# A change to a kernel

A Trainium2 kernel in Tile for eight cores. Each change is traced through the code before it is run; then its result is given, and at the end why.

## The inputs

From the reference program:

~~~python
kernel_name = 'mk_decoder_postln_d1_seqx_r4_97d4a1'
~~~

The reference program's inputs, by name, type and shape, before any split over the cores:

~~~text
x: bfloat16 [32, 128, 1024]
ctx_4096: bfloat16 [32, 128, 1024]
L0_attn_wq: bfloat16 [1024, 1024]
L0_attn_wk: bfloat16 [256, 1024]
L0_attn_wv: bfloat16 [256, 1024]
L0_attn_wo: bfloat16 [1024, 1024]
L0_xattn_weight: bfloat16 [128, 128, 3]
L0_ffn_A: bfloat16 [8, 16, 1024]
L0_ffn_B: bfloat16 [8, 1024, 16]
L0_ffn_Wr: bfloat16 [8, 1024]
L0_ffn_br: bfloat16 [8]
~~~

## The kernel

This version passes the check below.

~~~python
import math
import ml_dtypes
import numpy as np
from concourse import bass, mybir
from concourse.libnrt import PhysicalAddress, logical_to_physical_core_id
from concourse.kernels.custom_comms.operand import get_peer_info
B8 = ("core_a", "core_b", "hbm")
BF = mybir.dt.bfloat16
F32 = mybir.dt.float32
I32 = mybir.dt.int32
ACT = mybir.ActivationFunctionType
ALU = mybir.AluOpType
AX = mybir.AxisListType
ENG = mybir.EngineType
NB = 4
D = 1024
LN_EPS = 1e-5
COS_EPS = 1e-8
SCALE = 1.0 / math.sqrt(32.0)
HUGE = 3e38
SAFE = 1e30
def input_shard_spec():
    return {"x": (B8, None, None), "ctx_4096": (B8, None, None)}
def phys_of(logical):
    return PhysicalAddress.from_phys(logical_to_physical_core_id(logical))
def host_tables():
    ident = np.eye(128, dtype=np.float32)
    rot = np.zeros((128, 128), np.float32)
    for h in range(4):
        for d in range(16):
            rot[h * 32 + d, h * 32 + d + 16] = -1.0
            rot[h * 32 + d + 16, h * 32 + d] = 1.0
    up = np.arange(128)[None, :] >= np.arange(128)[:, None]
    mask_kq = np.where(up, HUGE, 0.0).astype(np.float32)
    mask_qk = np.where(up.T, HUGE, -HUGE).astype(np.float32)
    onehot = np.zeros((128, 64), np.float32)
    onehot[:, 31] = 1.0
    ones = np.ones((128, 128), np.float32)
    bf = np.concatenate([ident, rot.T, rot, mask_kq, mask_qk, ones, onehot], axis=1)
    inv = 1.0 / 10000.0 ** (np.arange(0, 32, 2, dtype=np.float32) / 32)
    fr = np.arange(128, dtype=np.float32)[:, None] * inv[None, :]
    emb = np.concatenate([fr, fr], axis=-1).T
    cs = np.concatenate([np.tile(np.cos(emb), (4, 1)), np.tile(np.sin(emb), (4, 1))], axis=1)
    return np.ascontiguousarray(bf.astype(ml_dtypes.bfloat16)), np.ascontiguousarray(cs.astype(np.float32))
def kernel(tc, ins, outs):
    nc = tc.nc
    x, ctx = ins["x"], ins["ctx_4096"]
    wq, wk, wv, wo = (ins["L0_attn_w" + s] for s in "qkvo")
    xw = ins["L0_xattn_weight"]
    fA, fB, fW, fb = (ins["L0_ffn_" + s] for s in ("A", "B", "Wr", "br"))
    out = outs[0]
    nc.scalar.preload_act_table_set("natural_log_exp_and_others")
    bf_np, cs_np = host_tables()
    bf_dram = nc.inline_tensor(bf_np, name="tab_bf")
    cs_dram = nc.inline_tensor(cs_np, name="tab_cs")
    with (
        tc.sbuf_pool(name="keep", bufs=1) as keep,
        tc.sbuf_pool(name="work", bufs=1) as work,
        tc.sbuf_pool(name="tiny", bufs=4) as tiny,
        tc.tile_pool(name="dram", bufs=1, space=bass.MemoryType.DRAM) as dram,
        tc.psum_pool(name="ps", bufs=1) as ps,
    ):
        def small(name):
            return ps.tile([128, 512], F32, tag="y", bufs=4, name=name)
        def smallb(name):
            return ps.tile([128, 8, 128], BF, tag="y", bufs=4, name=name)
        gath = dram.tile([NB, 7, 128, D], BF, name="gath")
        wr16 = dram.tile([16, D], BF, name="wr16")
        rnd = dram.tile([NB * D + 1], F32, name="rnd")
        simd = dram.tile([2, NB * D + 4], BF, name="simd")
        x_sb = keep.tile([128, NB, D], BF, name="x_sb")
        xT = keep.tile([128, 8, 512], BF, name="xT")
        wkT = keep.tile([128, 8, 256], BF, name="wkT")
        wvT = keep.tile([128, 8, 256], BF, name="wvT")
        wqT = keep.tile([128, 8, 2, 4, 128], BF, name="wqT")
        woT = keep.tile([128, 2, 4, D], BF, name="woT")
        wqN = [keep.tile([128, 8, 512], BF, name=f"wqN{c}") for c in range(2)]
        kT = keep.tile([128, 2, 2, 512], BF, name="kT")
        V = keep.tile([128, NB, 256], BF, name="V")
        t1 = keep.tile([128, 2, 4, 512], BF, name="t1")
        t2 = keep.tile([128, 2, 4, 512], BF, name="t2")
        attnT = keep.tile([128, 2, 4, 512], BF, name="attnT")
        S = keep.tile([128, 3, NB, D], BF, name="S")
        AT = keep.tile([128, 8, 144], BF, name="AT")
        Bt = keep.tile([128, 128, 8], BF, name="Bt")
        Wc = keep.tile([128, 3, 128], BF, name="Wc")
        brow = keep.tile([1, 8], BF, name="brow")
        tb = keep.tile([128, 832], BF, name="tb")
        cs = keep.tile([128, 256], F32, name="cs")
        epsln = keep.tile([128, 1], F32, name="epsln")
        acc = keep.tile([128, NB, 8], F32, name="acc")
        flag = keep.tile([1, NB], I32, name="flag")
        x1 = [keep.tile([128, D], BF, name=f"x1_{b}") for b in range(NB)]
        x2 = [keep.tile([128, D], BF, name=f"x2_{b}") for b in range(NB)]
        ot = [keep.tile([128, D], BF, name=f"ot_{b}") for b in range(NB)]
        loT = [keep.tile([128, 128], BF, name=f"loT_{b}") for b in range(NB)]
        ident, rotT, rot, mask_kq, mask_qk, ones = (tb[:, i * 128:(i + 1) * 128] for i in range(6))
        onehot = tb[:, 768:832]
        cosb = cs[:, 0:128].unsqueeze(1).to_broadcast([128, 4, 128])
        sinb = cs[:, 128:256].unsqueeze(1).to_broadcast([128, 4, 128])
        def v4(ap):
            return ap.rearrange("p (b s) -> p b s", b=4)
        def bsl(b):
            return slice(b * 128, (b + 1) * 128)
        nc.scalar.dma_start(out=cs[:], in_=cs_dram[:, :])
        nc.sync.dma_start(out=tb[:], in_=bf_dram[:, :])
        for b in range(NB):
            nc.sync.dma_start(out=x_sb[:, b, :], in_=x[b, :, :])
        for c in range(2):
            nc.sync.dma_start_transpose(wkT[:, :, bsl(c)], wk[bsl(c), :])
        def load_wq(c):
            for r in range(4):
                nc.sync.dma_start_transpose(wqN[c][:, :, bsl(r)], wq[bsl(c * 4 + r), :])
        load_wq(0)
        for c in range(2):
            nc.sync.dma_start_transpose(wvT[:, :, bsl(c)], wv[bsl(c), :])
        e = [work.tile([128, D], BF, tag="g", bufs=7, name=f"cx{b}") for b in range(NB)]
        for b in range(NB):
            nc.sync.dma_start(out=e[b][:], in_=ctx[b, :, :])
        load_wq(1)
        for t in range(8):
            nc.sync.dma_start_transpose(woT[:, :, :, bsl(t)].rearrange("p c r o -> p (c r) o"), wo[bsl(t), :])
        xwn = work.tile([128, 128, 3], BF, name="xwn")
        nc.sync.dma_start(out=xwn[:], in_=xw[:, :, :])
        nc.sync.dma_start(out=brow[:], in_=fb[:].unsqueeze(0))
        for i in range(2):
            nc.sync.dma_start(out=wr16[i * 8:(i + 1) * 8, :], in_=fW[:, :])
        bn = work.tile([128, 8, 8, 16], BF, name="bn")
        nc.sync.dma_start(out=bn[:].rearrange("p h o r -> p h (o r)"),
                          in_=fB[:, :, :].rearrange("h (p o) r -> p h (o r)", o=8))
        nc.sync.dma_start_transpose(AT[:, :, 0:128], fA[:, :, :].rearrange("h r d -> (h r) d"))
        nc.sync.dma_start_transpose(AT[:, :, 128:144], wr16[:, :])
        nc.vector.memset(epsln[:], LN_EPS)
        for b in range(NB):
            p = smallb("xp")
            for i in range(8):
                nc.tensor.transpose(p[:, i, :], x_sb[:, b, bsl(i)], ident)
            (nc.scalar.copy if b % 2 else nc.vector.tensor_copy)(xT[:, :, bsl(b)], p[:])
        kps = []
        for c in range(2):
            p = small("kp")
            for i in range(8):
                nc.tensor.matmul(p[:], wkT[:, i, bsl(c)], xT[:, i, :], start=(i == 0), stop=(i == 7))
            kc = work.tile([128, 512], BF, tag="kc", bufs=2, name="kc")
            ks = work.tile([128, 512], BF, tag="ks", bufs=2, name="ks")
            nc.vector.tensor_mul(v4(kc[:]), v4(p[:]), cosb)
            nc.vector.tensor_mul(v4(ks[:]), v4(p[:]), sinb)
            kps.append((kc, ks))
        for c in range(2):
            kc, ks = kps[c]
            p1, p2 = small("k1"), small("k2")
            nc.tensor.matmul(p1[:], ident, kc[:], start=True, stop=False)
            nc.tensor.matmul(p1[:], rotT, ks[:], start=False, stop=True)
            nc.scalar.copy(kT[:, 0, c, :], p1[:])
            nc.tensor.matmul(p2[:], rot, kc[:], start=True, stop=False)
            nc.tensor.matmul(p2[:], ident, ks[:], start=False, stop=True)
            nc.scalar.copy(kT[:, 1, c, :], p2[:])
        def v_proj():
            for b in range(NB):
                p = small("vp")
                for i in range(8):
                    nc.tensor.matmul(p[:, 0:256], xT[:, i, bsl(b)], wvT[:, i, :], start=(i == 0), stop=(i == 7))
                nc.scalar.copy(V[:, b, :], p[:, 0:256])
        def q_proj(c, g):
            p = small("qp")
            for i in range(8):
                nc.tensor.matmul(p[:], wqT[:, i, c, g, :], xT[:, i, :], start=(i == 0), stop=(i == 7))
            nc.vector.tensor_mul(v4(t1[:, c, g, :]), v4(p[:]), cosb)
            nc.vector.tensor_mul(v4(t2[:, c, g, :]), v4(p[:]), sinb)
        def q_perm(c):
            for r in range(4):
                nc.vector.tensor_copy(wqT[:, :, c, :, r * 32:(r + 1) * 32],
                                      wqN[c][:, :, bsl(r)].rearrange("p i (g d) -> p i g d", g=4))
        q_perm(0)
        for g in range(4):
            q_proj(0, g)
        v_proj()
        def attention(c, b):
            bs = bsl(b)
            for h in range(2):
                sc = ps.tile([128, 2, 512], F32, tag="sc", name="sc")
                for v, t in ((0, t1), (1, t2)):
                    for j in range(2):
                        r = h * 2 + j
                        rs = slice(r * 32, (r + 1) * 32)
                        nc.tensor.matmul(sc[:, j, :].rearrange("p (g q) -> p g q", g=4),
                                         kT[rs, v, c, bs], t[rs, c, :, bs], start=(v == 0), stop=(v == 1))
                P = work.tile([128, 2, 4, 128], BF, tag="P", bufs=4, name="P")
                Pv = P[:].rearrange("p r g q -> p (r g) q")
                nc.scalar.activation(P[:].rearrange("p r g q -> p r (g q)"), sc[:], ACT.Exp, scale=SCALE,
                                     accum_out=acc[:, b, c * 4 + h:c * 4 + h + 1])
                nc.gpsimd.affine_select(out=Pv, in_=Pv, pattern=[[0, 8], [1, 128]], compare_op=ALU.is_ge,
                                        fill=0.0, base=0, channel_multiplier=-1)
                ol = ps.tile([128, 2, 2, 128], F32, tag="ol", bufs=2, name="ol")
                for u in range(2):
                    for j in range(2):
                        hv = (c * 4 + h * 2 + j) * 32
                        lhs = ones[:, 0:32] if u else V[:, b, hv:hv + 32]
                        for g in range(4):
                            nc.tensor.matmul(ol[g * 32:(g + 1) * 32, u, j, :], lhs, P[:, j, g, :],
                                             start=True, stop=True)
                lr = work.tile([128, 2, 128], F32, tag="lr", bufs=2, name="lr")
                nc.scalar.activation(lr[:], ol[:, 1], ACT.Ln)
                rr = work.tile([128, 2, 128], F32, tag="rr", bufs=2, name="rr")
                nc.scalar.activation(rr[:], lr[:], ACT.Exp, scale=-1.0, accum_out=acc[:, b, c * 4 + 2 + h:c * 4 + 3 + h])
                nc.vector.tensor_mul(attnT[:, c, h * 2:h * 2 + 2, bs], ol[:, 0], rr[:])
        def attention_true_max(c, b):
            bs = bsl(b)
            ol = small("olm")
            for r in range(4):
                rs = slice(r * 32, (r + 1) * 32)
                hv = (c * 4 + r) * 32
                s = small("sm")
                for g in range(4):
                    for v, t in ((0, t1), (1, t2)):
                        nc.tensor.matmul(s[:, bsl(g)], t[rs, c, g, bs], kT[rs, v, c, bs], start=(v == 0), stop=(v == 1))
                sm = work.tile([128, 4, 128], F32, tag="sm", name="sm")
                nc.vector.tensor_tensor(sm[:], v4(s[:]), mask_qk.unsqueeze(1).to_broadcast([128, 4, 128]), ALU.min)
                m = tiny.tile([128, 4], F32, tag="m", name="m")
                nc.vector.tensor_reduce(m[:], sm[:], axis=AX.X, op=ALU.max)
                nm = tiny.tile([128, 4], F32, tag="nmx", name="nmx")
                nc.vector.tensor_scalar(nm[:], m[:], -SCALE, None, ALU.mult)
                pm = work.tile([128, 4, 128], BF, tag="P", bufs=4, name="pm")
                z = tiny.tile([128, 4], F32, tag="zx", name="zx")
                for g in range(4):
                    nc.scalar.activation(pm[:, g, :], sm[:, g, :], ACT.Exp, bias=nm[:, g:g + 1], scale=SCALE,
                                         accum_out=z[:, g:g + 1])
                rz = tiny.tile([128, 4], F32, tag="rzx", name="rzx")
                nc.vector.reciprocal(rz[:], z[:])
                nc.vector.tensor_mul(pm[:], pm[:], rz[:].unsqueeze(2).to_broadcast([128, 4, 128]))
                pt = smallb("pt")
                for g in range(4):
                    nc.tensor.transpose(pt[:, g, :], pm[:, g, :], ident)
                pts = work.tile([128, 512], BF, tag="ks", bufs=2, name="pts")
                nc.vector.tensor_copy(v4(pts[:]), pt[:, 0:4, :])
                for g in range(4):
                    nc.tensor.matmul(ol[g * 32:(g + 1) * 32, bsl(r)], V[:, b, hv:hv + 32], pts[:, bsl(g)],
                                     start=True, stop=True)
            nc.vector.tensor_copy(attnT[:, c, :, bs], v4(ol[:]))
        def layernorm(y, dst):
            st = tiny.tile([128, 2, 6], F32, tag="st", name="st")
            for h in range(2):
                nc.vector.bn_stats(st[:, h, :], y[h][:])
            mv = tiny.tile([128, 2], F32, tag="mv", name="mv")
            nc.vector.bn_aggr(mv[:], st[:])
            lv = tiny.tile([128, 1], F32, tag="lv", name="lv")
            nc.scalar.activation(lv[:], mv[:, 1:2], ACT.Ln, bias=epsln[:])
            rs = tiny.tile([128, 1], F32, tag="rs", name="rs")
            nc.scalar.activation(rs[:], lv[:], ACT.Exp, scale=-0.5)
            nb = tiny.tile([128, 1], F32, tag="nb", name="nb")
            nc.vector.tensor_scalar(dst[:, 0:512], y[0][:], mv[:, 0:1], rs[:], ALU.subtract, ALU.mult)
            nc.gpsimd.tensor_scalar(nb[:], mv[:, 0:1], rs[:], -1.0, ALU.mult, ALU.mult)
            nc.scalar.activation(dst[:, 512:1024], y[1][:], ACT.Identity, bias=nb[:], scale=rs[:])
        def stage_a(b):
            y = [small("y1a"), small("y1b")]
            for h in range(2):
                hs = slice(h * 512, (h + 1) * 512)
                nc.tensor.matmul(y[h][:], ident, x_sb[:, b, hs], start=True, stop=False)
                for i in range(8):
                    nc.tensor.matmul(y[h][:], attnT[:, i // 4, i % 4, bsl(b)], woT[:, i // 4, i % 4, hs],
                                     start=False, stop=(i == 7))
            layernorm(y, x1[b])
        def stage_b(b):
            g = [work.tile([128, D], BF, tag="g", bufs=7, name=f"g{k}") for k in range(3)]
            for k in (1, 0, 2):
                nc.vector.tensor_mul(g[k][:], x1[b][:], S[:, k, b, :])
            y = [small("y2a"), small("y2b")]
            for h in range(2):
                hs = slice(h * 512, (h + 1) * 512)
                nc.tensor.matmul(y[h][:], ident, x1[b][:, hs], start=True, stop=False)
                nc.tensor.matmul(y[h][:], Wc[:, 1, :], g[1][:, hs], start=False, stop=False)
                a0 = 1 if h == 0 else 0
                nc.tensor.matmul(y[h][:, a0:512], Wc[:, 0, :], g[0][:, h * 512 + a0 - 1:h * 512 + 511],
                                 start=False, stop=False)
                a1 = 512 if h == 0 else 511
                nc.tensor.matmul(y[h][:, 0:a1], Wc[:, 2, :], g[2][:, h * 512 + 1:h * 512 + 1 + a1],
                                 start=False, stop=True)
            layernorm(y, x2[b])
        def stage_c1(b):
            p = smallb("x2p")
            for i in range(8):
                nc.tensor.transpose(p[:, i, :], x2[b][:, bsl(i)], ident)
            x2T = work.tile([128, D], BF, tag="g", bufs=7, name="x2T")
            nc.vector.tensor_copy(x2T[:].rearrange("p (i s) -> p i s", i=8), p[:])
            f = small("f1")
            for i in range(8):
                nc.tensor.matmul(f[:, 0:136], x2T[:, bsl(i)], AT[:, i, 0:136], start=(i == 0), stop=False)
            nc.tensor.matmul(f[:, 128:136], ones[0:1, :], brow[:], start=False, stop=True)
            nm = tiny.tile([128, 1], F32, tag="nm", name="nm")
            nc.vector.tensor_reduce(nm[:], f[:, 128:136], axis=AX.X, op=ALU.max, negate=True)
            ex = tiny.tile([128, 8], F32, tag="ex", name="ex")
            z = tiny.tile([128, 1], F32, tag="z", name="z")
            nc.scalar.activation(ex[:], f[:, 128:136], ACT.Exp, bias=nm[:], accum_out=z[:])
            rz = tiny.tile([128, 1], F32, tag="rz", name="rz")
            nc.vector.reciprocal(rz[:], z[:])
            sx = tiny.tile([128, 8], F32, tag="sx", name="sx")
            nc.vector.tensor_scalar(sx[:], ex[:], rz[:], 16.0, ALU.mult, ALU.mult)
            lo_ = work.tile([128, 8, 16], BF, tag="lo", bufs=2, name="lo")
            nc.vector.tensor_mul(lo_[:], f[:, 0:128].rearrange("p (h r) -> p h r", h=8),
                                 sx[:].unsqueeze(2).to_broadcast([128, 8, 16]))
            p = smallb("lop")
            nc.tensor.transpose(p[:, 0, :], lo_[:].rearrange("p h r -> p (h r)"), ident)
            nc.vector.tensor_copy(loT[b][:], p[:, 0, :])
        def stage_c2(b):
            y = [small("y3a"), small("y3b")]
            for h in range(2):
                hs = slice(h * 512, (h + 1) * 512)
                nc.tensor.matmul(y[h][:], loT[b][:], Bt[:].rearrange("p a b -> p (a b)")[:, hs],
                                 start=True, stop=False)
                nc.tensor.matmul(y[h][:], ident, x2[b][:, hs], start=False, stop=True)
            layernorm(y, ot[b])
        def guard(b):
            lm = tiny.tile([128, 1], F32, tag="lm", name="lm")
            nc.vector.tensor_reduce(lm[:], acc[:, b, :], axis=AX.X, op=ALU.max)
            bad = tiny.tile([128, 1], BF, tag="bad", name="bad")
            nc.vector.tensor_scalar(bad[:], lm[:], SAFE, None, ALU.is_gt)
            pf = small("pf")
            nc.tensor.matmul(pf[0:1, 0:1], ones[:, 0:1], bad[:], start=True, stop=True)
            nc.vector.tensor_copy(flag[:, b:b + 1], pf[0:1, 0:1])
        def stage(s, b):
            {"A": stage_a, "B": stage_b, "C": stage_c1, "E": stage_c2, "G": guard,
             "0": lambda b: attention(0, b), "1": lambda b: attention(1, b)}[s](b)
        def stages(text):
            for s in text.split():
                stage(s[0], int(s[1]))
        attention(0, 0)
        pss = small("pss")
        for b in range(NB):
            e2 = work.tile([128, D], BF, tag="g", bufs=7, name="e2")
            nc.scalar.activation(e2[:], e[b][:], ACT.Square)
            ed = work.tile([128, D], BF, tag="g", bufs=7, name="ed")
            nc.gpsimd.memset(ed[:, 0:1], 0.0)
            nc.gpsimd.tensor_mul(ed[:, 1:D], e[b][:, 1:D], e[b][:, 0:D - 1])
            for j, src in ((0, e2), (1, ed)):
                for q in range(8):
                    m = b * 8 + q
                    nc.tensor.matmul(pss[0:32, j * 128:(j + 1) * 128], onehot[:, 31 - m:63 - m], src[:, bsl(q)],
                                     start=(m == 0 and j == 0), stop=(m == 31 and j == 1), skip_group_check=True)
        ss = work.tile([32, 256], F32, name="ss")
        nc.vector.tensor_copy(ss[:], pss[0:32, 0:256])
        lg = work.tile([32, 128], F32, name="lg")
        nc.vector.tensor_scalar(lg[:], ss[:, 0:128], COS_EPS * COS_EPS, None, ALU.max)
        nc.scalar.activation(lg[:], lg[:], ACT.Ln)
        rn = work.tile([32, 128], F32, name="rn")
        nc.scalar.activation(rn[:], lg[:], ACT.Exp, scale=-0.5)
        zz = work.tile([1, 2], F32, name="zz")
        nc.vector.memset(zz[:], 0.0)
        zb = work.tile([1, 8], BF, name="zb")
        nc.vector.memset(zb[:], 0.0)
        nc.sync.dma_start(out=rnd[0:1].unsqueeze(0), in_=zz[:, 0:1])
        nc.sync.dma_start(out=simd[:, 0:1].rearrange("j o -> o j"), in_=zb[:, 0:2])
        nc.sync.dma_start(out=simd[:, NB * D + 1:NB * D + 4].unsqueeze(0), in_=zb[:, 0:6].rearrange("o (j f) -> o j f", j=2))
        nc.sync.dma_start(out=rnd[1:NB * D + 1].rearrange("(q t) -> q t", t=128), in_=rn[:])
        rns = work.tile([32, 128], F32, name="rns")
        nc.sync.dma_start(out=rns[:], in_=rnd[0:NB * D].rearrange("(q t) -> q t", t=128))
        sim = work.tile([32, 2, 128], BF, name="sim")
        tmp = work.tile([32, 2, 128], F32, name="tmp")
        nc.vector.tensor_mul(tmp[:, 1, :], ss[:, 0:128], rn[:])
        nc.vector.tensor_mul(sim[:, 1, :], tmp[:, 1, :], rn[:])
        nc.vector.tensor_mul(tmp[:, 0, :], ss[:, 128:256], rn[:])
        nc.vector.tensor_mul(sim[:, 0, :], tmp[:, 0, :], rns[:])
        nc.sync.dma_start(out=simd[:, 1:NB * D + 1].rearrange("j (q t) -> q j t", t=128), in_=sim[:])
        for k in (1, 0, 2):
            lo = 0
            for j in range(3):
                hi = next((c for c in range(128) if (3 * c + k) // 128 > j), 128)
                off = 2 - k + (1 if j == 2 else 0)
                src = simd[j % 2, off:off + NB * D]
                nc.sync.dma_start(out=S[lo:hi, k, :, :].rearrange("p b f -> p (b f)"),
                                  in_=src.partition_broadcast(hi - lo))
                lo = hi
        bn2 = work.tile([128, 8, 8, 16], BF, name="bn2")
        nc.gpsimd.tensor_copy(bn2[:], bn[:].rearrange("p h o r -> p o h r"))
        p = smallb("bp")
        for i in range(8):
            nc.tensor.transpose(p[:, i, :], bn2[:, i].rearrange("p h r -> p (h r)"), ident)
        nc.scalar.copy(Bt[:].rearrange("p a b -> p b a"), p[:])
        p = smallb("xwp")
        for k in range(3):
            nc.tensor.transpose(p[:, k, :], xwn[:, :, k], ident)
        nc.scalar.copy(Wc[:], p[:, 0:3, :])
        q_perm(1)
        for g in range(4):
            q_proj(1, g)
        with tc.collective(replica_groups=[list(range(8))], shared_outs=[gath[:]], sems=4) as cc:
            def finish(b):
                fv = nc.values_load(flag[0:1, b:b + 1], min_val=0, max_val=128)
                with tc.If(fv > 0, preferred_fallthrough_block=False):
                    for c in range(2):
                        attention_true_max(c, b)
                    stages(f"A{b} B{b} C{b} E{b}")
                for arm in tc.SwitchCoreId(engines=[ENG.Pool, ENG.SP], n=128):
                    r = arm.logical % 8
                    if r == 0:
                        if b == 0:
                            cc.wait_entry_barrier(synchronizes=[gath[:]])
                        ov = out[:, :, :].rearrange("(r b) p f -> b r p f", b=NB)
                        nc.sync.dma_start(out=ov[b, 0], in_=ot[b][:])
                        inc = 0
                        for q in range(1, 8):
                            peer = get_peer_info(phys_of(arm.logical + q), arm.pa)
                            inc += peer.peer_dma_mask.bit_count()
                        cc.wait_inc(cc.sems[b], inc, acquire=[gath[:]])
                        nc.sync.dma_start(out=ov[b, 1:8], in_=gath[b])
                    else:
                        peer = get_peer_info(arm.pa, phys_of(arm.logical - r))
                        cc.remote_dma(gath[b, r - 1], ot[b][:], remote_sem=cc.sems[b],
                                      pid=peer.peer_pid, routing_id=peer.peer_routing_id,
                                      dma_engine_mask=peer.peer_dma_mask)
            stages("10 G0 01 A0 11 G1 B0 02 C0 A1 E0 12 G2 B1")
            finish(0)
            stages("03 C1 A2 E1 13 G3 B2")
            finish(1)
            stages("C2 A3 E2 B3")
            finish(2)
            stages("C3 E3")
            finish(3)
~~~

## The check

Each version is built for the chip and then run in the instruction-level simulator with its race detector on. The run must end, and the outputs must be finite and agree with the reference within bounds. A version can fail by a data race, a semaphore race, a deadlock, NaN or inf, wrong values, a read of memory that it has not written, or a refusal by the build. The simulator fills memory that was never written with NaN and refuses most reads of bytes that still belong to an earlier tile. Tile gives a tile its slot at its first write; tiles of one tag take their slots in the order in which the code first writes them, while other ready work may be reordered; a deadlock over slots is found when the kernel is built. The race detector takes semaphore waits and drains, with what follows from them, as order. Queue order serves between TensorE's matmuls and transposes, except in the row-tile case below; on another engine it does not order a compute instruction's write after an earlier compute instruction's read, whatever the distance. It also counts as data races, when nothing orders them, two engines on one PSUM bank and 32-partition quadrant, reads included; two matmuls from different row tiles of one tiling mode into one bank and quadrant; and two Pool instructions in which different Q7 cores both read or both write the same 16 partitions, the cores being counted from each operand's start partition. A wait on an engine's compute instruction covers its earlier compute instructions. Most reads of SBUF or PSUM bytes last written under another tensor's name are refused, padding included.

## Change 1, to the kernel above

~~~diff
--- before.py
+++ after.py
@@ -60,10 +60,22 @@
         tc.tile_pool(name="dram", bufs=1, space=bass.MemoryType.DRAM) as dram,
         tc.psum_pool(name="ps", bufs=1) as ps,
     ):
+        spare = {"on": False, "half": None}
         def small(name):
+            if spare["on"]:
+                return ps.tile([128, 512], F32, tag="ol", bufs=2, name=name)
             return ps.tile([128, 512], F32, tag="y", bufs=4, name=name)
         def smallb(name):
-            return ps.tile([128, 8, 128], BF, tag="y", bufs=4, name=name)
+            return ps.tile([128, 8, 128], BF, tag="ol" if spare["on"] else "y", bufs=2 if spare["on"] else 4, name=name)
+        def half(name):
+            if not spare["on"]:
+                return small(name)
+            if spare["half"] is None:
+                t = ps.tile([128, 2, 512], F32, tag="sc", name=name)
+                spare["half"] = t[:, 1, :]
+                return t[:, 0, :]
+            t, spare["half"] = spare["half"], None
+            return t
         gath = dram.tile([NB, 7, 128, D], BF, name="gath")
         wr16 = dram.tile([16, D], BF, name="wr16")
         rnd = dram.tile([NB * D + 1], F32, name="rnd")
@@ -175,38 +187,40 @@
         for g in range(4):
             q_proj(0, g)
         v_proj()
-        def attention(c, b):
-            bs = bsl(b)
-            for h in range(2):
-                sc = ps.tile([128, 2, 512], F32, tag="sc", name="sc")
-                for v, t in ((0, t1), (1, t2)):
-                    for j in range(2):
-                        r = h * 2 + j
-                        rs = slice(r * 32, (r + 1) * 32)
-                        nc.tensor.matmul(sc[:, j, :].rearrange("p (g q) -> p g q", g=4),
-                                         kT[rs, v, c, bs], t[rs, c, :, bs], start=(v == 0), stop=(v == 1))
-                P = work.tile([128, 2, 4, 128], BF, tag="P", bufs=4, name="P")
-                Pv = P[:].rearrange("p r g q -> p (r g) q")
-                nc.scalar.activation(P[:].rearrange("p r g q -> p r (g q)"), sc[:], ACT.Exp, scale=SCALE,
-                                     accum_out=acc[:, b, c * 4 + h:c * 4 + h + 1])
-                nc.gpsimd.affine_select(out=Pv, in_=Pv, pattern=[[0, 8], [1, 128]], compare_op=ALU.is_ge,
-                                        fill=0.0, base=0, channel_multiplier=-1)
-                ol = ps.tile([128, 2, 2, 128], F32, tag="ol", bufs=2, name="ol")
-                for u in range(2):
-                    for j in range(2):
-                        hv = (c * 4 + h * 2 + j) * 32
-                        lhs = ones[:, 0:32] if u else V[:, b, hv:hv + 32]
-                        for g in range(4):
-                            nc.tensor.matmul(ol[g * 32:(g + 1) * 32, u, j, :], lhs, P[:, j, g, :],
-                                             start=True, stop=True)
-                lr = work.tile([128, 2, 128], F32, tag="lr", bufs=2, name="lr")
-                nc.scalar.activation(lr[:], ol[:, 1], ACT.Ln)
-                rr = work.tile([128, 2, 128], F32, tag="rr", bufs=2, name="rr")
-                nc.scalar.activation(rr[:], lr[:], ACT.Exp, scale=-1.0, accum_out=acc[:, b, c * 4 + 2 + h:c * 4 + 3 + h])
-                nc.vector.tensor_mul(attnT[:, c, h * 2:h * 2 + 2, bs], ol[:, 0], rr[:])
+        probs = {}
+        def att_scores(c, b, h):
+            sc = ps.tile([128, 2, 512], F32, tag="sc", name="sc")
+            for v, t in ((0, t1), (1, t2)):
+                for j in range(2):
+                    r = h * 2 + j
+                    rs = slice(r * 32, (r + 1) * 32)
+                    nc.tensor.matmul(sc[:, j, :].rearrange("p (g q) -> p g q", g=4),
+                                     kT[rs, v, c, bsl(b)], t[rs, c, :, bsl(b)], start=(v == 0), stop=(v == 1))
+            P = work.tile([128, 2, 4, 128], BF, tag="P", bufs=4, name="P")
+            Pv = P[:].rearrange("p r g q -> p (r g) q")
+            nc.scalar.activation(P[:].rearrange("p r g q -> p r (g q)"), sc[:], ACT.Exp, scale=SCALE,
+                                 accum_out=acc[:, b, c * 4 + h:c * 4 + h + 1])
+            nc.gpsimd.affine_select(out=Pv, in_=Pv, pattern=[[0, 8], [1, 128]], compare_op=ALU.is_ge,
+                                    fill=0.0, base=0, channel_multiplier=-1)
+            probs[c, b, h] = P
+        def att_values(c, b, h):
+            P = probs.pop((c, b, h))
+            ol = ps.tile([128, 2, 2, 128], F32, tag="ol", bufs=2, name="ol")
+            for u in (1, 0):
+                for j in range(2):
+                    hv = (c * 4 + h * 2 + j) * 32
+                    lhs = ones[:, 0:32] if u else V[:, b, hv:hv + 32]
+                    for g in range(4):
+                        nc.tensor.matmul(ol[g * 32:(g + 1) * 32, u, j, :], lhs, P[:, j, g, :],
+                                         start=True, stop=True)
+            lr = work.tile([128, 2, 128], F32, tag="lr", bufs=2, name="lr")
+            nc.scalar.activation(lr[:], ol[:, 1], ACT.Ln)
+            rr = work.tile([128, 2, 128], F32, tag="rr", bufs=2, name="rr")
+            nc.scalar.activation(rr[:], lr[:], ACT.Exp, scale=-1.0, accum_out=acc[:, b, c * 4 + 2 + h:c * 4 + 3 + h])
+            nc.vector.tensor_mul(attnT[:, c, h * 2:h * 2 + 2, bsl(b)], ol[:, 0], rr[:])
         def attention_true_max(c, b):
             bs = bsl(b)
-            ol = small("olm")
+            ol = ps.tile([128, 2, 512], F32, tag="sc", name="olm")[:, 0, :]
             for r in range(4):
                 rs = slice(r * 32, (r + 1) * 32)
                 hv = (c * 4 + r) * 32
@@ -236,159 +250,233 @@
                 for g in range(4):
                     nc.tensor.matmul(ol[g * 32:(g + 1) * 32, bsl(r)], V[:, b, hv:hv + 32], pts[:, bsl(g)],
                                      start=True, stop=True)
-            nc.vector.tensor_copy(attnT[:, c, :, bs], v4(ol[:]))
-        def layernorm(y, dst):
-            st = tiny.tile([128, 2, 6], F32, tag="st", name="st")
-            for h in range(2):
-                nc.vector.bn_stats(st[:, h, :], y[h][:])
+            nc.vector.tensor_copy(attnT[:, c, :, bs], v4(ol))
+        live = {}
+        def stats(key, h):
+            d = live[key]
+            if h == 0:
+                d["st"] = tiny.tile([128, 2, 6], F32, tag="st", name="st")
+            nc.vector.bn_stats(d["st"][:, h, :], d["y"][h][:])
+        def norm_scale(key):
+            d = live[key]
             mv = tiny.tile([128, 2], F32, tag="mv", name="mv")
-            nc.vector.bn_aggr(mv[:], st[:])
+            nc.vector.bn_aggr(mv[:], d["st"][:])
             lv = tiny.tile([128, 1], F32, tag="lv", name="lv")
             nc.scalar.activation(lv[:], mv[:, 1:2], ACT.Ln, bias=epsln[:])
             rs = tiny.tile([128, 1], F32, tag="rs", name="rs")
             nc.scalar.activation(rs[:], lv[:], ACT.Exp, scale=-0.5)
+            d["mv"], d["rs"] = mv, rs
+        def norm_apply(key, dst):
+            d = live.pop(key)
+            mv, rs, y = d["mv"], d["rs"], d["y"]
             nb = tiny.tile([128, 1], F32, tag="nb", name="nb")
+            nc.vector.tensor_scalar(nb[:], mv[:, 0:1], rs[:], -1.0, ALU.mult, ALU.mult)
             nc.vector.tensor_scalar(dst[:, 0:512], y[0][:], mv[:, 0:1], rs[:], ALU.subtract, ALU.mult)
-            nc.gpsimd.tensor_scalar(nb[:], mv[:, 0:1], rs[:], -1.0, ALU.mult, ALU.mult)
             nc.scalar.activation(dst[:, 512:1024], y[1][:], ACT.Identity, bias=nb[:], scale=rs[:])
-        def stage_a(b):
-            y = [small("y1a"), small("y1b")]
-            for h in range(2):
+        def stage_a(b, step):
+            key = ("A", b)
+            if step in "xy":
+                h = "xy".index(step)
+                if h == 0:
+                    live[key] = {"y": []}
+                else:
+                    stats(key, 0)
+                y = half("y1")
+                live[key]["y"].append(y)
                 hs = slice(h * 512, (h + 1) * 512)
-                nc.tensor.matmul(y[h][:], ident, x_sb[:, b, hs], start=True, stop=False)
+                nc.tensor.matmul(y[:], ident, x_sb[:, b, hs], start=True, stop=False)
                 for i in range(8):
-                    nc.tensor.matmul(y[h][:], attnT[:, i // 4, i % 4, bsl(b)], woT[:, i // 4, i % 4, hs],
+                    nc.tensor.matmul(y[:], attnT[:, i // 4, i % 4, bsl(b)], woT[:, i // 4, i % 4, hs],
                                      start=False, stop=(i == 7))
-            layernorm(y, x1[b])
-        def stage_b(b):
-            g = [work.tile([128, D], BF, tag="g", bufs=7, name=f"g{k}") for k in range(3)]
-            for k in (1, 0, 2):
-                nc.vector.tensor_mul(g[k][:], x1[b][:], S[:, k, b, :])
-            y = [small("y2a"), small("y2b")]
-            for h in range(2):
-                hs = slice(h * 512, (h + 1) * 512)
-                nc.tensor.matmul(y[h][:], ident, x1[b][:, hs], start=True, stop=False)
-                nc.tensor.matmul(y[h][:], Wc[:, 1, :], g[1][:, hs], start=False, stop=False)
-                a0 = 1 if h == 0 else 0
-                nc.tensor.matmul(y[h][:, a0:512], Wc[:, 0, :], g[0][:, h * 512 + a0 - 1:h * 512 + 511],
-                                 start=False, stop=False)
-                a1 = 512 if h == 0 else 511
-                nc.tensor.matmul(y[h][:, 0:a1], Wc[:, 2, :], g[2][:, h * 512 + 1:h * 512 + 1 + a1],
-                                 start=False, stop=True)
-            layernorm(y, x2[b])
-        def stage_c1(b):
-            p = smallb("x2p")
-            for i in range(8):
-                nc.tensor.transpose(p[:, i, :], x2[b][:, bsl(i)], ident)
-            x2T = work.tile([128, D], BF, tag="g", bufs=7, name="x2T")
-            nc.vector.tensor_copy(x2T[:].rearrange("p (i s) -> p i s", i=8), p[:])
-            f = small("f1")
-            for i in range(8):
-                nc.tensor.matmul(f[:, 0:136], x2T[:, bsl(i)], AT[:, i, 0:136], start=(i == 0), stop=False)
-            nc.tensor.matmul(f[:, 128:136], ones[0:1, :], brow[:], start=False, stop=True)
-            nm = tiny.tile([128, 1], F32, tag="nm", name="nm")
-            nc.vector.tensor_reduce(nm[:], f[:, 128:136], axis=AX.X, op=ALU.max, negate=True)
-            ex = tiny.tile([128, 8], F32, tag="ex", name="ex")
-            z = tiny.tile([128, 1], F32, tag="z", name="z")
-            nc.scalar.activation(ex[:], f[:, 128:136], ACT.Exp, bias=nm[:], accum_out=z[:])
-            rz = tiny.tile([128, 1], F32, tag="rz", name="rz")
-            nc.vector.reciprocal(rz[:], z[:])
-            sx = tiny.tile([128, 8], F32, tag="sx", name="sx")
-            nc.vector.tensor_scalar(sx[:], ex[:], rz[:], 16.0, ALU.mult, ALU.mult)
-            lo_ = work.tile([128, 8, 16], BF, tag="lo", bufs=2, name="lo")
-            nc.vector.tensor_mul(lo_[:], f[:, 0:128].rearrange("p (h r) -> p h r", h=8),
-                                 sx[:].unsqueeze(2).to_broadcast([128, 8, 16]))
-            p = smallb("lop")
-            nc.tensor.transpose(p[:, 0, :], lo_[:].rearrange("p h r -> p (h r)"), ident)
-            nc.vector.tensor_copy(loT[b][:], p[:, 0, :])
-        def stage_c2(b):
-            y = [small("y3a"), small("y3b")]
-            for h in range(2):
-                hs = slice(h * 512, (h + 1) * 512)
-                nc.tensor.matmul(y[h][:], loT[b][:], Bt[:].rearrange("p a b -> p (a b)")[:, hs],
-                                 start=True, stop=False)
-                nc.tensor.matmul(y[h][:], ident, x2[b][:, hs], start=False, stop=True)
-            layernorm(y, ot[b])
+            elif step == "m":
+                stats(key, 1)
+                norm_scale(key)
+            else:
+                norm_apply(key, x1[b])
+        def stage_b(b, step):
+            key = ("B", b)
+            if step == "x":
+                y = [half("y2a"), half("y2b")]
+                g = [work.tile([128, D], BF, tag="g", bufs=7, name=f"g{k}") for k in range(3)]
+                live[key] = {"y": y, "g": g}
+                nc.vector.tensor_mul(g[1][:], x1[b][:], S[:, 1, b, :])
+                for h in range(2):
+                    hs = slice(h * 512, (h + 1) * 512)
+                    nc.tensor.matmul(y[h][:], ident, x1[b][:, hs], start=True, stop=False)
+                for h in range(2):
+                    hs = slice(h * 512, (h + 1) * 512)
+                    nc.tensor.matmul(y[h][:], Wc[:, 1, :], g[1][:, hs], start=False, stop=False)
+                for k in (0, 2):
+                    nc.vector.tensor_mul(g[k][:], x1[b][:], S[:, k, b, :])
+            elif step == "y":
+                y, g = live[key]["y"], live[key]["g"]
+                for h in range(2):
+                    a0 = 1 if h == 0 else 0
+                    nc.tensor.matmul(y[h][:, a0:512], Wc[:, 0, :], g[0][:, h * 512 + a0 - 1:h * 512 + 511],
+                                     start=False, stop=False)
+                for h in range(2):
+                    a1 = 512 if h == 0 else 511
+                    nc.tensor.matmul(y[h][:, 0:a1], Wc[:, 2, :], g[2][:, h * 512 + 1:h * 512 + 1 + a1],
+                                     start=False, stop=True)
+            elif step == "m":
+                stats(key, 0)
+                stats(key, 1)
+                norm_scale(key)
+            else:
+                norm_apply(key, x2[b])
+        def stage_c(b, step):
+            key = ("C", b)
+            if step == "x":
+                p = smallb("x2p")
+                for i in range(8):
+                    nc.tensor.transpose(p[:, i, :], x2[b][:, bsl(i)], ident)
+                x2T = work.tile([128, D], BF, tag="g", bufs=7, name="x2T")
+                nc.vector.tensor_copy(x2T[:].rearrange("p (i s) -> p i s", i=8), p[:])
+                live[key] = x2T
+            elif step == "y":
+                x2T = live[key]
+                f = small("f1")
+                for i in range(8):
+                    nc.tensor.matmul(f[:, 0:136], x2T[:, bsl(i)], AT[:, i, 0:136], start=(i == 0), stop=False)
+                nc.tensor.matmul(f[:, 128:136], ones[0:1, :], brow[:], start=False, stop=True)
+                nm = tiny.tile([128, 1], F32, tag="nm", name="nm")
+                nc.vector.tensor_reduce(nm[:], f[:, 128:136], axis=AX.X, op=ALU.max, negate=True)
+                ex = tiny.tile([128, 8], F32, tag="ex", name="ex")
+                z = tiny.tile([128, 1], F32, tag="z", name="z")
+                nc.scalar.activation(ex[:], f[:, 128:136], ACT.Exp, bias=nm[:], accum_out=z[:])
+                live[key] = f, ex, z
+            else:
+                f, ex, z = live.pop(key)
+                rz = tiny.tile([128, 1], F32, tag="rz", name="rz")
+                nc.vector.reciprocal(rz[:], z[:])
+                sx = tiny.tile([128, 8], F32, tag="sx", name="sx")
+                nc.vector.tensor_scalar(sx[:], ex[:], rz[:], 16.0, ALU.mult, ALU.mult)
+                lo_ = work.tile([128, 8, 16], BF, tag="lo", bufs=2, name="lo")
+                nc.vector.tensor_mul(lo_[:], f[:, 0:128].rearrange("p (h r) -> p h r", h=8),
+                                     sx[:].unsqueeze(2).to_broadcast([128, 8, 16]))
+                p = smallb("lop")
+                nc.tensor.transpose(p[:, 0, :], lo_[:].rearrange("p h r -> p (h r)"), ident)
+                nc.vector.tensor_copy(loT[b][:], p[:, 0, :])
+        def stage_e(b, step):
+            key = ("E", b)
+            if step == "x":
+                y = [half("y3a"), half("y3b")]
+                live[key] = {"y": y}
+                for h in range(2):
+                    hs = slice(h * 512, (h + 1) * 512)
+                    nc.tensor.matmul(y[h][:], ident, x2[b][:, hs], start=True, stop=False)
+                for h in range(2):
+                    hs = slice(h * 512, (h + 1) * 512)
+                    nc.tensor.matmul(y[h][:], loT[b][:], Bt[:].rearrange("p a b -> p (a b)")[:, hs],
+                                     start=False, stop=True)
+            elif step == "m":
+                stats(key, 0)
+                stats(key, 1)
+                norm_scale(key)
+            else:
+                norm_apply(key, ot[b])
         def guard(b):
             lm = tiny.tile([128, 1], F32, tag="lm", name="lm")
             nc.vector.tensor_reduce(lm[:], acc[:, b, :], axis=AX.X, op=ALU.max)
             bad = tiny.tile([128, 1], BF, tag="bad", name="bad")
             nc.vector.tensor_scalar(bad[:], lm[:], SAFE, None, ALU.is_gt)
-            pf = small("pf")
-            nc.tensor.matmul(pf[0:1, 0:1], ones[:, 0:1], bad[:], start=True, stop=True)
-            nc.vector.tensor_copy(flag[:, b:b + 1], pf[0:1, 0:1])
-        def stage(s, b):
-            {"A": stage_a, "B": stage_b, "C": stage_c1, "E": stage_c2, "G": guard,
-             "0": lambda b: attention(0, b), "1": lambda b: attention(1, b)}[s](b)
-        def stages(text):
-            for s in text.split():
-                stage(s[0], int(s[1]))
-        attention(0, 0)
-        pss = small("pss")
-        for b in range(NB):
+            pf = ps.tile([128, 2, 2, 128], F32, tag="ol", bufs=2, name="pf")
+            nc.tensor.matmul(pf[0:1, 0, 0, 0:1], ones[:, 0:1], bad[:], start=True, stop=True)
+            nc.vector.tensor_copy(flag[:, b:b + 1], pf[0:1, 0, 0, 0:1])
+        prods = []
+        def products(b):
             e2 = work.tile([128, D], BF, tag="g", bufs=7, name="e2")
+            ed = work.tile([128, D], BF, tag="g", bufs=7, name="ed")
+            prods.append((e2, ed))
             nc.scalar.activation(e2[:], e[b][:], ACT.Square)
-            ed = work.tile([128, D], BF, tag="g", bufs=7, name="ed")
+            eng = nc.vector if b % 2 else nc.gpsimd
             nc.gpsimd.memset(ed[:, 0:1], 0.0)
-            nc.gpsimd.tensor_mul(ed[:, 1:D], e[b][:, 1:D], e[b][:, 0:D - 1])
-            for j, src in ((0, e2), (1, ed)):
+            eng.tensor_mul(ed[:, 1:D], e[b][:, 1:D], e[b][:, 0:D - 1])
+        sims = {}
+        def column_sums(b):
+            if b == 0:
+                sims["pss"] = small("pss")
+            pss = sims["pss"]
+            for j, src in enumerate(prods[b]):
                 for q in range(8):
                     m = b * 8 + q
                     nc.tensor.matmul(pss[0:32, j * 128:(j + 1) * 128], onehot[:, 31 - m:63 - m], src[:, bsl(q)],
                                      start=(m == 0 and j == 0), stop=(m == 31 and j == 1), skip_group_check=True)
-        ss = work.tile([32, 256], F32, name="ss")
-        nc.vector.tensor_copy(ss[:], pss[0:32, 0:256])
-        lg = work.tile([32, 128], F32, name="lg")
-        nc.vector.tensor_scalar(lg[:], ss[:, 0:128], COS_EPS * COS_EPS, None, ALU.max)
-        nc.scalar.activation(lg[:], lg[:], ACT.Ln)
-        rn = work.tile([32, 128], F32, name="rn")
-        nc.scalar.activation(rn[:], lg[:], ACT.Exp, scale=-0.5)
-        zz = work.tile([1, 2], F32, name="zz")
-        nc.vector.memset(zz[:], 0.0)
-        zb = work.tile([1, 8], BF, name="zb")
-        nc.vector.memset(zb[:], 0.0)
-        nc.sync.dma_start(out=rnd[0:1].unsqueeze(0), in_=zz[:, 0:1])
-        nc.sync.dma_start(out=simd[:, 0:1].rearrange("j o -> o j"), in_=zb[:, 0:2])
-        nc.sync.dma_start(out=simd[:, NB * D + 1:NB * D + 4].unsqueeze(0), in_=zb[:, 0:6].rearrange("o (j f) -> o j f", j=2))
-        nc.sync.dma_start(out=rnd[1:NB * D + 1].rearrange("(q t) -> q t", t=128), in_=rn[:])
-        rns = work.tile([32, 128], F32, name="rns")
-        nc.sync.dma_start(out=rns[:], in_=rnd[0:NB * D].rearrange("(q t) -> q t", t=128))
-        sim = work.tile([32, 2, 128], BF, name="sim")
-        tmp = work.tile([32, 2, 128], F32, name="tmp")
-        nc.vector.tensor_mul(tmp[:, 1, :], ss[:, 0:128], rn[:])
-        nc.vector.tensor_mul(sim[:, 1, :], tmp[:, 1, :], rn[:])
-        nc.vector.tensor_mul(tmp[:, 0, :], ss[:, 128:256], rn[:])
-        nc.vector.tensor_mul(sim[:, 0, :], tmp[:, 0, :], rns[:])
-        nc.sync.dma_start(out=simd[:, 1:NB * D + 1].rearrange("j (q t) -> q j t", t=128), in_=sim[:])
-        for k in (1, 0, 2):
-            lo = 0
-            for j in range(3):
-                hi = next((c for c in range(128) if (3 * c + k) // 128 > j), 128)
-                off = 2 - k + (1 if j == 2 else 0)
-                src = simd[j % 2, off:off + NB * D]
-                nc.sync.dma_start(out=S[lo:hi, k, :, :].rearrange("p b f -> p (b f)"),
-                                  in_=src.partition_broadcast(hi - lo))
-                lo = hi
-        bn2 = work.tile([128, 8, 8, 16], BF, name="bn2")
-        nc.gpsimd.tensor_copy(bn2[:], bn[:].rearrange("p h o r -> p o h r"))
-        p = smallb("bp")
-        for i in range(8):
-            nc.tensor.transpose(p[:, i, :], bn2[:, i].rearrange("p h r -> p (h r)"), ident)
-        nc.scalar.copy(Bt[:].rearrange("p a b -> p b a"), p[:])
-        p = smallb("xwp")
-        for k in range(3):
-            nc.tensor.transpose(p[:, k, :], xwn[:, :, k], ident)
-        nc.scalar.copy(Wc[:], p[:, 0:3, :])
+        def similarities():
+            pss = sims["pss"]
+            ss = work.tile([32, 256], F32, name="ss")
+            nc.vector.tensor_copy(ss[:], pss[0:32, 0:256])
+            lg = work.tile([32, 128], F32, name="lg")
+            nc.vector.tensor_scalar(lg[:], ss[:, 0:128], COS_EPS * COS_EPS, None, ALU.max)
+            nc.scalar.activation(lg[:], lg[:], ACT.Ln)
+            rn = work.tile([32, 128], F32, name="rn")
+            nc.scalar.activation(rn[:], lg[:], ACT.Exp, scale=-0.5)
+            zz = work.tile([1, 2], F32, name="zz")
+            nc.vector.memset(zz[:], 0.0)
+            zb = work.tile([1, 8], BF, name="zb")
+            nc.vector.memset(zb[:], 0.0)
+            nc.sync.dma_start(out=rnd[0:1].unsqueeze(0), in_=zz[:, 0:1])
+            nc.sync.dma_start(out=simd[:, 0:1].rearrange("j o -> o j"), in_=zb[:, 0:2])
+            nc.sync.dma_start(out=simd[:, NB * D + 1:NB * D + 4].unsqueeze(0), in_=zb[:, 0:6].rearrange("o (j f) -> o j f", j=2))
+            nc.sync.dma_start(out=rnd[1:NB * D + 1].rearrange("(q t) -> q t", t=128), in_=rn[:])
+            rns = work.tile([32, 128], F32, name="rns")
+            nc.sync.dma_start(out=rns[:], in_=rnd[0:NB * D].rearrange("(q t) -> q t", t=128))
+            sim = work.tile([32, 2, 128], BF, name="sim")
+            tmp = work.tile([32, 2, 128], F32, name="tmp")
+            nc.vector.tensor_mul(tmp[:, 1, :], ss[:, 0:128], rn[:])
+            nc.vector.tensor_mul(sim[:, 1, :], tmp[:, 1, :], rn[:])
+            nc.vector.tensor_mul(tmp[:, 0, :], ss[:, 128:256], rn[:])
+            nc.vector.tensor_mul(sim[:, 0, :], tmp[:, 0, :], rns[:])
+            nc.sync.dma_start(out=simd[:, 1:NB * D + 1].rearrange("j (q t) -> q j t", t=128), in_=sim[:])
+            for k in (1, 0, 2):
+                lo = 0
+                for j in range(3):
+                    hi = next((c for c in range(128) if (3 * c + k) // 128 > j), 128)
+                    off = 2 - k + (1 if j == 2 else 0)
+                    src = simd[j % 2, off:off + NB * D]
+                    nc.sync.dma_start(out=S[lo:hi, k, :, :].rearrange("p b f -> p (b f)"),
+                                      in_=src.partition_broadcast(hi - lo))
+                    lo = hi
+        def small_weights():
+            bn2 = work.tile([128, 8, 8, 16], BF, name="bn2")
+            nc.gpsimd.tensor_copy(bn2[:], bn[:].rearrange("p h o r -> p o h r"))
+            p = smallb("bp")
+            for i in range(8):
+                nc.tensor.transpose(p[:, i, :], bn2[:, i].rearrange("p h r -> p (h r)"), ident)
+            nc.scalar.copy(Bt[:].rearrange("p a b -> p b a"), p[:])
+            p = smallb("xwp")
+            for k in range(3):
+                nc.tensor.transpose(p[:, k, :], xwn[:, :, k], ident)
+            nc.scalar.copy(Wc[:], p[:, 0:3, :])
+        def run(text):
+            for t in text.split():
+                kind, n = t[0], int(t[1])
+                if kind in "SP":
+                    (att_scores if kind == "S" else att_values)(n, int(t[2]), "ab".index(t[3]))
+                elif kind in "ABCE":
+                    {"A": stage_a, "B": stage_b, "C": stage_c, "E": stage_e}[kind](n, t[2])
+                elif kind == "Q":
+                    q_proj(1, n)
+                elif kind == "Y":
+                    column_sums(n)
+                elif kind == "G":
+                    guard(n)
+                elif kind == "T":
+                    similarities()
+                elif kind == "W":
+                    small_weights()
         q_perm(1)
-        for g in range(4):
-            q_proj(1, g)
+        for b in range(NB):
+            products(b)
         with tc.collective(replica_groups=[list(range(8))], shared_outs=[gath[:]], sems=4) as cc:
             def finish(b):
                 fv = nc.values_load(flag[0:1, b:b + 1], min_val=0, max_val=128)
                 with tc.If(fv > 0, preferred_fallthrough_block=False):
+                    spare["on"] = True
                     for c in range(2):
                         attention_true_max(c, b)
-                    stages(f"A{b} B{b} C{b} E{b}")
+                    run(" ".join(f"{k[0]}{b}{i}" for k in ("Axymn", "Bxymn", "Cxyz", "Exmn") for i in k[1:]))
+                    spare["on"] = False
                 for arm in tc.SwitchCoreId(engines=[ENG.Pool, ENG.SP], n=128):
                     r = arm.logical % 8
                     if r == 0:
@@ -407,11 +495,15 @@
                         cc.remote_dma(gath[b, r - 1], ot[b][:], remote_sem=cc.sems[b],
                                       pid=peer.peer_pid, routing_id=peer.peer_routing_id,
                                       dma_engine_mask=peer.peer_dma_mask)
-            stages("10 G0 01 A0 11 G1 B0 02 C0 A1 E0 12 G2 B1")
-            finish(0)
-            stages("03 C1 A2 E1 13 G3 B2")
-            finish(1)
-            stages("C2 A3 E2 B3")
-            finish(2)
-            stages("C3 E3")
-            finish(3)
+            with tc.manual_schedule(engines={ENG.PE, ENG.Activation, ENG.DVE}):
+                run("S00a Y0 Y1 P00a S00b Q0 P00b S01a Y2 Y3 P01a S01b T0 Q1 P01b S02a Q2 P02a S02b Q3 P02b "
+                    "S10a W0 P10a S10b P10b S11a G0 A0x P11a S11b A0y P11b S03a A0m P03a S03b A0n G1 "
+                    "B0x P03b S12a A1x B0y B0m P12a S12b A1y B0n P12b C0x A1m G2 C0y A1n C0z E0x "
+                    "B1x E0m B1y E0n")
+                finish(0)
+                run("S13a A2x B1m P13a S13b A2y B1n P13b C1x A2m G3 C1y A2n C1z E1x B2x E1m B2y E1n")
+                finish(1)
+                run("A3x B2m A3y B2n C2x A3m C2y A3n C2z E2x B3x E2m B3y E2n")
+                finish(2)
+                run("B3m B3n C3x C3y C3z E3x E3m E3n")
+                finish(3)
~~~

### Trace

1. Hunks in order.
- Allocators: `small`/`smallb` switch between tag "y" (4 slots) and "ol" (2); `half` hands out the two banks of an "sc" tile.
- Attention: split into `att_scores` and `att_values`; `u` now runs 1 then 0; `olm` moves to "sc".
- Layernorm: split into `stats`, `norm_scale`, `norm_apply`; `nb` moves from Pool to DVE.
- Stages A, B, C, E: cut into steps with state in `live`; in E the identity matmul comes first.
- Guard: `pf` moves to tag "ol".
- Context: `products` for all four b run before the collective; `column_sums`, `similarities`, `small_weights` become functions; odd b multiply on DVE.
- `finish`: sets `spare["on"]` inside the If. The body runs under `tc.manual_schedule` on PE, Activation, DVE.

2. PSUM space. "y" takes 4 banks. "sc" is [128,2,512] F32, 4 KiB, 2 banks. "ol" takes 2 banks of 2 KiB. `smallb` is 8*128*2 = 2048 B and `pf` is 2*2*128*4 = 2048 B, so neither enlarges a slot. The total is 8 of 8 banks.

3. Strings and keys. "S00a" gives n=0, b=0, h=0; "A0x" gives step x. In the If, the join yields A0x A0y A0m A0n, B0x..n, C0xyz, E0xmn. `norm_apply` pops each key and C's z step pops its own, so keys ("A",0) and the rest are free before finish(0) recreates them. `probs` gets one S before each P; 13a and 13b are in the second run. All 16 pairs appear.

4. Dependencies in the run. S10a needs all of t1/t2 for c=1: Q0..Q3 come before P02b, ahead of it. G0 follows P10b, which writes the last column of acc[:,0]. G1 follows P11b, G2 follows P12b, G3 follows P13b. A0x follows P10b, A1x P11b, A2x P12b, A3x P13b. B0x reads S (T0) and Wc (W0), both earlier; E0x reads Bt (W0). finish(b) comes after Gb and Ebn for every b.

5. "y" slots in program order. Y0 opens pss; Q0 takes a second; T0 reads pss before Q1. W0 takes bp and xwp. A0x, A0y hold two until A0n. B0x takes two, A1x makes three, A1y four. B0n ends two; C0x makes three with x2p, whose copy is in that step. C0y adds f, and A1's two end at A1n. C0z uses lop; E0x brings two, B1x two more: four, while lop has been copied. E0n ends two before finish(0). Middle: A2x three, A2y four, B1n drops to two. Then C1x, C1y, C1z, E1x, B2x repeat the pattern. Last: B3 holds two, B3n releases, C3 and E3 run alone. Every fifth request follows the last read of a released tile, so program order closes no cycle here.

6. "sc" and "ol". Each S needs the sc slot after the previous S's Exp; that Exp precedes it on ACT. Each P takes one ol and ends in its own mul; G's pf is read by its own copy. In the If, "sc" serves olm c=0, olm c=1, then A, B, E, one at a time; `spare["half"]` is back to None after each pair. `sm`, `pt`, x2p, f, lop fit in the two ol slots. The two live y tiles of B1 are untouched.

7. Can the "g" tag deadlock? It has 7 slots. cx0..3 hold 4. e2_0, ed_0, e2_1 take the remaining 3. ed_1 takes cx0's slot after products(0). e2_2 takes cx1's slot after products(1). Then e2_0, ed_0, e2_1, ed_1, e2_2, cx2, cx3 fill all 7. ed_2 must wait for the reader of e2_0 and ed_0, which is Y0, written later and inside the manual schedule. Y0 on PE stands after the S00a score matmuls, which need kT, t1, t2 and the free sc slot, and Y0 needs e2_0, ed_0, onehot and one "y" slot. None of these needs ed_2 or e2_3. Y0 frees two slots: ed_2 and e2_3 get them. ed_2's mul and e2_2's Square end cx2, giving ed_3 a slot; Y1 frees more. P00a, the first PE work that waits on a manual ACT instruction, comes after Y0 and Y1. So even an order in which ACT does Square e2_3 after Y0, then the Exp, closes no cycle. Only a barrier across engines at entry of the manual block or of the collective would close a cycle. No printed line states one; `cc.wait_entry_barrier` stands separately, in one arm.

8. Later "g" use. B0x needs 3, x2T 1. B1's three are read by B1y before finish(0), so the If's B (3) and C (1) have free slots; likewise B2y before finish(1) and B3y before finish(2).

9. The `u` order. Is Ln on `ol[:, 1]` now able to run while PE writes `ol[:, 0]` in the same bank and quadrant? The Trainium skill's PSUM page says such a pair collides. Tile tracks at bank granularity and serialises two engines on one bank of a tensor, so Ln waits for all 16 matmuls, including the u=0 ones. The mul reads `ol[:, 0]` after rr, which follows Ln.

10. Accumulation. In B and E two groups are open at once, in separate banks (two y tiles, or the halves of sc), so one `start=True` does not clear the other's bits. pss starts only at m=0, j=0; its other columns find clear bits and overwrite. The PSUM page allows `first_mm` on the first matmul alone with disjoint columns. Q0, P00a and the rest write other banks in between.

11. Row tiles. Scores with K=32 put j=0 and j=1 in separate banks of sc; h=1 reuses the slot only after Exp read it. In true-max each `s` holds one r; reuse waits for the read by `nc.vector.tensor_tensor(sm[:]...`. In A, DVE stats reads bank 0 while PE writes bank 1: separate banks.

12. Operands. `nb` on DVE takes mv[:,0:1], pointer rs, immediate -1.0, all SBUF from partition 0. The odd-b `eng.tensor_mul` writes bf16 at byte 2, a multiple of its element size, while Pool's memset writes bytes 0..1: disjoint, and PE waits for both. `pf[0:1, 0, 0, 0:1]` is written before the copy reads it. In the If `half` results are APs; `y[h][:]`, `y[:, a0:512]` and `v4(ol)` remain valid slices.

13. Tiny tags with 4 slots: st, mv and rs have at most two live (A1 with B0, E0 with B1). lr/rr have 2, P has 4 with one in flight per pair; no shortage. The If rewrites attnT, x1, x2, ot of its own b; Tile tracks those accesses.

14. Weighing. The riskiest access is ed_2's first write, which needs a slot released by Y0 inside the manual block; it is closed by the run's opening "S00a Y0 Y1 P00a", where PE reaches Y0 with no need of ed_2. The remaining doubt is how the manual block treats earlier instructions and the Ifs inside it. No data race, bank conflict or unwritten read follows from the printed lines. The forecast is a pass, with deadlock as the next most likely result.

Verdict before the run: it passes the check (chance of passing: 73 in 100).

### Result

The version passed the check.

## Why change 1 passed

A near version deadlocked:

~~~text
concourse.bass_interp.DeadlockException: Deadlock detected!
Tile sm_1176 (needed by I-1174, BassTileConditionalBlock from kernel.py::462) is waiting for a slot of tag 'y' of pool 'ps' (bufs=4); only 2 of that tag's slots are held (by y2a_1131, y2b_1132), but this control-flow block can't start until as many are free as its body uses.
If the tiles on a line above must be live at the same time, raise bufs= for their tag or give some of them another tag.
Core 0, ins I-1575, BassTileSwitchBlock from kernel.py::466 deadlocked waiting for instruction I-1574, InstActivation from kernel.py::263 to complete in instruction I-1575
[cut]
~~~

From that version to this one (the hunks that bear on the fault; one other is left out):

~~~diff
--- before.py
+++ after.py
@@ -61,8 +61,20 @@
         tc.psum_pool(name="ps", bufs=1) as ps,
     ):
+        spare = {"on": False, "half": None}
         def small(name):
+            if spare["on"]:
+                return ps.tile([128, 512], F32, tag="ol", bufs=2, name=name)
             return ps.tile([128, 512], F32, tag="y", bufs=4, name=name)
         def smallb(name):
-            return ps.tile([128, 8, 128], BF, tag="y", bufs=4, name=name)
+            return ps.tile([128, 8, 128], BF, tag="ol" if spare["on"] else "y", bufs=2 if spare["on"] else 4, name=name)
+        def half(name):
+            if not spare["on"]:
+                return small(name)
+            if spare["half"] is None:
+                t = ps.tile([128, 2, 512], F32, tag="sc", name=name)
+                spare["half"] = t[:, 1, :]
+                return t[:, 0, :]
+            t, spare["half"] = spare["half"], None
+            return t
         gath = dram.tile([NB, 7, 128, D], BF, name="gath")
         wr16 = dram.tile([16, D], BF, name="wr16")
@@ -209,5 +221,5 @@
         def attention_true_max(c, b):
             bs = bsl(b)
-            ol = small("olm")
+            ol = ps.tile([128, 2, 512], F32, tag="sc", name="olm")[:, 0, :]
             for r in range(4):
                 rs = slice(r * 32, (r + 1) * 32)
@@ -239,5 +251,5 @@
                     nc.tensor.matmul(ol[g * 32:(g + 1) * 32, bsl(r)], V[:, b, hv:hv + 32], pts[:, bsl(g)],
                                      start=True, stop=True)
-            nc.vector.tensor_copy(attnT[:, c, :, bs], v4(ol[:]))
+            nc.vector.tensor_copy(attnT[:, c, :, bs], v4(ol))
         live = {}
         def stats(key, h):
@@ -285,5 +297,5 @@
             key = ("B", b)
             if step == "x":
-                y = [small("y2a"), small("y2b")]
+                y = [half("y2a"), half("y2b")]
                 g = [work.tile([128, D], BF, tag="g", bufs=7, name=f"g{k}") for k in range(3)]
                 live[key] = {"y": y, "g": g}
@@ -349,5 +361,5 @@
             key = ("E", b)
             if step == "x":
-                y = [small("y3a"), small("y3b")]
+                y = [half("y3a"), half("y3b")]
                 live[key] = {"y": y}
                 for h in range(2):
@@ -461,7 +473,9 @@
                 fv = nc.values_load(flag[0:1, b:b + 1], min_val=0, max_val=128)
                 with tc.If(fv > 0, preferred_fallthrough_block=False):
+                    spare["on"] = True
                     for c in range(2):
                         attention_true_max(c, b)
                     run(" ".join(f"{k[0]}{b}{i}" for k in ("Axymn", "Bxymn", "Cxyz", "Exmn") for i in k[1:]))
+                    spare["on"] = False
                 for arm in tc.SwitchCoreId(engines=[ENG.Pool, ENG.SP], n=128):
                     r = arm.logical % 8
~~~

The place most likely to break was the correction block inside `finish(b)`. The message gives the deciding rule: a control-flow block "can't start until as many are free as its body uses". In the near version the If body took its PSUM tiles through `small` and `smallb`, all tag 'y' with 4 slots. At an If, `y2a_1131` and `y2b_1132` held two. They are stage B tiles of the next batch: `B1x` and `B1y` stand before `finish(0)`, while `B1m` and `B1n`, which read and release them, come after. The message does not name the `finish` it means; the same pattern repeats at `finish(1)` and `finish(2)`. On the engines under `tc.manual_schedule` the release stays behind the block, and the block waits for the release.

In the passing version `spare["on"] = True` sends the body's `small` and `smallb` to tag "ol" and its `half` tiles to "sc", and `olm` is itself allocated under "sc", so the body needs no 'y' slot. Every `att_scores` and `att_values` tile issued before a `finish` has its last read before it, and so does guard's `pf`. Both tags can therefore drain before the block, while B1's two tiles stay live in 'y'.

On a chip. No chip run of this version is shown, and a pass in the simulator leaves that open.

The trace in hindsight. The forecast was right. Step 6 decided it: it put the If's tiles in "sc" and "ol" and left "the two live y tiles of B1" untouched, without stating that a block needs its slots free at its start. Step 8 applied the same accounting to "g": with the If needing up to its four, the last reads of the next batch's three precede each `finish`. Step 13's bound holds, but its second pair is false: "st, mv and rs have at most two live (A1 with B0, E0 with B1)". At E0 only E0 is live in those tags, because `stats` for B1 first runs in `B1m`, after `finish(0)`. Steps 7 and 14 rested on a guess about how the manual block treats earlier instructions; the pass settles that doubt and the slot doubt for the build.

To carry over. When a Tile change keeps tiles live across a conditional block, with their release ordered after it, count per tag the slots the block's body uses and check that they can all be free before the block starts.
